# A change to a kernel

A Trainium2 kernel in raw Bass. Each change is traced through the code before it is run; then its result is given, and at the end why.

## The inputs

From the reference program:

~~~python
kernel_name = 'mk_seq_postln_d1_jaxref_r8_9eb48a'
~~~

The reference program's inputs, by name, type and shape:

~~~text
L0_attn_hidden_states: float32 [16, 256, 256]
L0_attn_qkv_w: float32 [6144, 256]
L0_attn_out_w: float32 [256, 2048]
L0_attn_gate_w: float32 [2048, 256]
L0_attn_norm_w: float32 [2048]
L0_ffn_gate_w: float32 [256, 64]
L0_ffn_bias: float32 [64]
L0_ffn_w_gate: float32 [64, 256, 96]
L0_ffn_w_up: float32 [64, 256, 96]
L0_ffn_w_down: float32 [64, 96, 256]
L0_ffn_ws_gate: float32 [256, 96]
L0_ffn_ws_up: float32 [256, 96]
L0_ffn_ws_down: float32 [96, 256]
~~~

## The kernel

This version passes the check below. Parts that the changes do not touch are left out, as marked.

~~~python
import concourse.bass as bass
from concourse import mybir
from contextlib import ExitStack
F32 = mybir.dt.float32
F16 = mybir.dt.float16
U32 = mybir.dt.uint32
ALU = mybir.AluOpType
ACT = mybir.ActivationFunctionType
P = 128
SEQS, T, HID = 16, 256, 256
TOK = SEQS * T
HEADS, HD = 32, 64
INNER = HEADS * HD
QH = 4
NQ = HEADS // QH
STEPS = SEQS * NQ
NT = T // P
NC = HID // P
QW, GW, OW = NC * 3 * 256, NC * 256, 2 * HID
# ... lines 20 to 22 left out
EXP, TOPK, GROUPS, TOPG, FF = 64, 6, 8, 4, 96
CAP = 2 * ((2 * 128) * TOPK // EXP)
ROUTE_SCALE = 2.5
PAIRS = EXP // 2
ROW = HID + EXP
TILES = EXP * CAP // P
KINDS = 3
BLOCK = 32
REST = CAP - BLOCK
NEG = -1e30
REGIONS = 2
FAR = 16384.0
RING = 21
# ... lines 36 to 42 stand in the diff
FACT = 4
KEPT = 10
UEV = 4
UNITS_AHEAD = 8
LAST = STEPS - 1
# ... lines 48 to 56 left out
    before = sum(len(split_ranges(i)) + 1 for i in range(quad))
    return before + part * len(split_ranges(quad)) // PARTS + 1
def experts_of(t):
    g, kind = t // KINDS, t % KINDS
# ... lines 61 to 67 left out
    for sem, v in waits:
# ... lines 69 to 71 left out
    def __init__(self, eng, sem, before, passed=None):
        self.eng, self.sem, self.before, self.n, self.passed = eng, sem, before, 0, passed
# ... lines 74 to 81 left out
def block_kernel(nc, x, xT, wprep, normw, decay, eye, tri, w_router, bias2, w_shared, w_shared_down,
# ... lines 83 to 92 left out
    with ExitStack() as ctx:
        def sb(name, shape, dt=F32):
            return ctx.enter_context(nc.sbuf_tensor(f"sb_{name}", shape, dt))
        def sem(name):
            return ctx.enter_context(nc.semaphore(name))
# ... lines 98 to 106 left out
        xn = sb("xn", [P, NT, HID])
        q32 = sb("q32", [P, 2, T])
        k32 = sb("k32", [P, 2, T])
        qh = [sb(f"qh{i}", [P, 2, T], F16) for i in range(2)]
# ... lines 111 to 113 left out
        v32 = sb("v32", [P, NT, QH * HD])
# ... lines 115 to 120 left out
        y32 = sb("y32", [P, 2 * T])
        yh = sb("yh", [P, 2 * T], F16)
        yl = sb("yl", [P, 2 * T], F16)
        sq = sb("sq", [P, 2 * T])
# ... lines 125 to 131 left out
        st6 = sb("st6", [P, 2, FIN, 6])
# ... lines 133 to 143 left out
        x1T = sb("x1T", [P, NC, T])
# ... lines 145 to 148 left out
        wsd = sb("wsd", [FF, HID])
        b2 = sb("b2", [P, NT, EXP])
        ident = sb("ident", [P, P])
# ... lines 152 to 179 left out
        slotc = sb("slotc", [EXP, 12 + 2 * TILES])
        pick_main, pick_rest = slotc[:, 0:4], slotc[:, 4:12]
        tile_main, tile_rest = slotc[:, 12:12 + TILES], slotc[:, 12 + TILES:12 + 2 * TILES]
        rowc = sb("rowc", [P, 2 * TILES + 8 * KINDS])
        region_less, dummy = rowc[:, 0:TILES], rowc[:, TILES:2 * TILES]
        onehot = rowc[:, 2 * TILES:2 * TILES + 8 * KINDS].rearrange("p (k n) -> p k n", k=KINDS)
        slotf = sb("slotf", [P, TILES])
        slotr = sb("slotr", [P, TILES])
        gathf = sb("gathf", [P, TILES])
        count_eq = sb("count_eq", [P, TILES])
        place = sb("place", [P, TILES])
        placed = sb("placed", [P, TILES])
        weight = sb("weight", [P, TILES])
        weights8 = sb("weights8", [P, 2, 8])
        gidx = sb("gidx", [P, TILES], U32)
        sidx = sb("sidx", [P, TILES], U32)
        zeros = sb("zeros", [P, HID])
        flat = stage[:, :, :].rearrange("p s n -> p (s n)")
        at = [0]
        def carve(parts, bufs, n):
            at.append(at[-1] + bufs * n)
# ... lines 201 to 208 stand in the diff
        mhT = [mhT[0][:, 0, :], mhT[0][:, 1, :], mhT[1][:, 0, :], mhT[1][:, 1, :]]
        ysb = [floats(a) for a in ql]
        mhs, mh = [a[:, :].bitcast(F32)[:, 0:2 * FF].rearrange("p (s n) -> p s n", s=2) for a in (yh, yl)]
        equal = [floats(a)[:, s * P:(s + 1) * P] for a in (*kh, *kl, *vh, *vl) for s in range(2)]
        equal += [a[:, s * P:(s + 1) * P] for a in (acc, xs) for s in range(4)]
        assert len(equal) == TILES
# ... lines 215 to 223 left out
        assert len(ring) == RING
# ... lines 225 to 228 left out
        y_last = x1T[:, :, :].rearrange("p c n -> p (c n)")
        yh_last, yl_last = [a[:, :, :].rearrange("p u n -> p (u n)") for a in (kh[0], kl[0])]
        sq_last = z[:, :, :].rearrange("p t n -> p (t n)")
        ring_gu = [s[:, 0:4 * NC * FF].rearrange("p (e c n) -> p e c n", e=2, c=NC) for s in ring]
        ring_d = [s[0:FF, 4 * NC * FF:PAIR_W].rearrange("p (e n) -> p e n", e=2) for s in ring]
# ... lines 234 to 238 left out
        def split_rows(b, kept, part):
            if kept:
                return xe[:, bass.ds((b - 1) * (2 * NC * T) + part * NC * T, NC * T)]
# ... lines 242 to 249 stand in the diff
        pS = ctx.enter_context(nc.psum_tensor("pS", [P, QH, 512], F32))
# ... lines 251 to 256 stand in the diff
        s_tri = sem("s_tri")
        s_nwin, s_nw = sem("s_nwin"), sem("s_nw")
        s_mhalf = sem("s_mhalf")
# ... lines 260 to 274 left out
        s_C = sem("s_C")
# ... lines 276 to 290 left out
        s_mask, s_w = sem("s_mask"), sem("s_w")
        s_wshh, s_wshl = sem("s_wshh"), sem("s_wshl")
        s_x1h, s_x1l = sem("s_x1h"), sem("s_x1l")
        s_x1s = sem("s_x1s")
        s_x1r = sem("s_x1r")
        s_un = sem("s_un")
        s_ugu, s_uact, s_ush = sem("s_ugu"), sem("s_uact"), sem("s_ush")
        s_udn, s_uev = sem("s_udn"), sem("s_uev")
        s_ust = [sem(f"s_ust{i}") for i in range(UEV)]
        s_cum, s_cume, s_car = sem("s_cum"), sem("s_cume"), sem("s_car")
        s_find = sem("s_find")
        s_rows = sem("s_rows")
        s_zero = sem("s_zero")
# ... lines 304 to 307 left out
        s_mT, s_xgT = sem("s_mT"), sem("s_xgT")
        s_mgu, s_mhs, s_mh = sem("s_mgu"), sem("s_mhs"), sem("s_mh")
        s_mht, s_mhT = sem("s_mht"), sem("s_mhT")
        s_md, s_wo = sem("s_md"), sem("s_wo")
        s_sc = [sem(f"s_sc{i}") for i in range(2)]
        s_idr = sem("s_idr")
        s_eq, s_place, s_sidx = sem("s_eq"), sem("s_place"), sem("s_sidx")
        s_ysb, s_mm = sem("s_ysb"), sem("s_mm")
        s_fl = [sem(f"s_fl{i}") for i in range(FINALS)]
        s_fp = sem("s_fp")
        s_fadd, s_fst, s_fag = sem("s_fadd"), sem("s_fst"), sem("s_fag")
        s_fv, s_frs, s_nm, s_fo, s_out = sem("s_fv"), sem("s_frs"), sem("s_nm"), sem("s_fo"), sem("s_out")
        block = ctx.enter_context(nc.Block())
        HALF = [(0, 64), (64, 128)]
        HALVES = [(0, T), (T, T + P)]
        def has(g):
            return not isinstance(g, int) or 0 <= g < STEPS
        def sequences(eng, step):
            for q in range(NQ):
                step(0, q)
            with eng.Fori(1, KEPT + 1) as b:
# ... lines 329 to 331 left out
                for q in range(NQ):
                    step(b, q)
            for q in range(NQ):
# ... lines 335 to 340 stand in the diff
            return whole_v[h % 2] if isinstance(h, int) and h < WHOLE else v32
        def behind(b):
            return not (isinstance(b, int) and b == 0)
        @block.sync
        def _(sp):
# ... lines 346 to 361 left out
            small = [(ident[:, :], eye), (triu32, tri), (wr[:, :, :], w_router), (b2[:, :, :], bias2),
                     (wsh, w_shared), (wsd[:, :], w_shared_down), (slotc[:, :], slot_consts), (rowc[:, :], row_consts)]
# ... lines 364 to 373 left out
            sp.dma_start(sums[UNITS_AHEAD * T:TOK, :].rearrange("(p r) m -> p r m", p=P),
                         zeros[:, :].unsqueeze(1).broadcast_to([P, (TOK - UNITS_AHEAD * T) // P, HID])).then_inc(s_zero, 16)
# ... lines 376 to 378 left out
            def load_tokens(b):
                sp.wait_ge(s_z, b)
                sp.dma_start(xn[:, :, :], x_t[bass.ds(b - 1, 1)].rearrange("o p t n -> (o p) t n")).then_inc(s_xn, 16)
            def store_x1(b):
                sp.wait_ge(s_x1, b)
                sp.dma_start(x1_t[bass.ds(b - 1, 1)].rearrange("o p t n -> (o p) t n"), xr[:, :, 0:HID]).then_inc(s_x1r, 16)
            def store_split(b):
                sp.wait_ge(s_x1l, b)
# ... lines 387 to 407 left out
            def load_pair(p):
                r = p % RING
                sp.dma_start(ring[r][:, 0:4 * NC * FF], w_experts[p]).then_inc(s_ring[p // 4], 16)
                sp.dma_start(ring[r][0:FF, 4 * NC * FF:PAIR_W], w_down[p]).then_inc(s_ring[p // 4], 16)
            def load_ahead(p):
                done = STEPS - NQ + last_quad(p) + 1
# ... lines 414 to 432 left out
            sp.wait_ge(s_C, STEPS - 1)
            load_pair(17)
            sp.wait_ge(s_D, STEPS)
# ... lines 436 to 439 left out
            sp.wait_ge(s_C, STEPS)
            sp.wait_ge(s_x1s, 16 * (SEQS - KEPT))
            for j in range(KEPT, SEQS - 1):
# ... lines 443 to 449 stand in the diff
                sp.wait_ge(s_sc[i], 16 * (TILES // 2))
            for c in range(FINALS):
                if c == 12:
                    sp.wait_ge(s_ugu, SEQS - 1)
                sp.dma_start(fin[c], regions[c]).then_inc(s_fl[c], 16)
            sp.wait_ge(s_out, 16 * FINALS)
        @block.tensor
        def _(pe):
            def group(dst, terms, **kw):
                for i, (a, m) in enumerate(terms):
                    last = nc.tensor.matmul(dst, a, m, start=(i == 0), stop=(i == len(terms) - 1), **kw)
                return last
# ... lines 462 to 467 left out
            def transposed(b, q, bank, cols):
                for u in range(2):
                    last = group(bank[:, u * T:(u + 1) * T],
# ... lines 471 to 476 left out
            def project_q(b, q, g):
# ... lines 478 to 481 left out
                transposed(b, q, pA, lambda c: c * 256).then_inc(s_q, 1)
            def project_k(b, q, g):
                weights_split(b, q, 1)
                wait(pe, s_ge, g)
                transposed(b, q, pB, lambda c: PART + c * 256).then_inc(s_k, 1)
# ... lines 487 to 494 left out
            def project_gate(b, q, g):
                weights_split(b, q, 3)
                pe.wait_ge(s_ke, g + 1)
                transposed(b, q, pB, lambda c: 3 * PART + c * 256).then_inc(s_g, 1)
# ... lines 499 to 511 left out
            def attention(q, h, bank=pC):
# ... lines 513 to 532 left out
                last.then_inc(s_C, 1)
# ... lines 534 to 549 left out
            def sum_squares(b, attended):
                bank_free(attended)
                pe.wait_ge(s_fold, b)
                for t in range(NT):
# ... lines 554 to 556 left out
                    last = group(pC[:, t:t + 1], [(s, ones[:, 0:1]) for s in squares])
                last.then_inc(s_ss, 1)
            def transpose_rows(b, attended):
                bank_free(attended)
                pe.wait_ge(s_x1, b)
                for t in range(NT):
                    for c in range(NC):
                        last = nc.tensor.transpose(pC[:, c * T + t * P:c * T + (t + 1) * P],
                                                   xr[:, t, c * P:(c + 1) * P], ident[:, :])
                last.then_inc(s_T, 1)
            def router(b, attended):
                bank_free(attended)
                pe.wait_ge(s_x1T, b)
                for t in range(NT):
                    last = group(pC[:, t * EXP:(t + 1) * EXP],
                                 [(x1T[:, c, t * P:(t + 1) * P], wr[:, c, :]) for c in range(NC)])
                last.then_inc(s_r, 1)
            def count(b, attended):
                bank_free(attended)
                pe.wait_ge(s_mask, b)
                nc.tensor.matmul(pC[:, 0:T], mask[:, 0:2, :], triu[:, 0:T], start=True, stop=False)
                nc.tensor.matmul(pC[:, P:T], mask[:, 1:3, :], triu[:, 0:P], start=False, stop=True).then_inc(s_cum, 1)
            def unit_gate_up(j):
                if j == 0:
                    pe.wait_ge(s_wshl, 1)
                    pe.wait_ge(s_ge, STEPS)
                if j == 1:
                    pe.wait_ge(s_Sm, 2 * STEPS)
                if j < KEPT:
                    pe.wait_ge(s_x1l, j + 1)
                elif j < SEQS - 1:
                    pe.wait_ge(s_un, 16 * (SEQS - 1 - KEPT))
# ... lines 589 to 595 stand in the diff
                                  for c in range(NC) for w, t in PASSES])
                last.then_inc(s_ugu, 1)
            def unit_down(j):
# ... lines 599 to 607 stand in the diff
                    pe.wait_ge(done, b)
            def step(b, q):
                g = b * NQ + q
                project_q(b, q, g)
# ... lines 612 to 633 left out
            def spread_ids(n):
                for i in range(EQB):
                    t = n * EQB + i
                    last = nc.tensor.matmul(pId[n][:, i * P:(i + 1) * P], slotf[:, t:t + 1].broadcast_to([P, P]), ident[:, :],
                                            start=True, stop=True)
                last.then_inc(s_idr, 1)
# ... lines 640 to 646 left out
            attention(NQ - 1, LAST, pA)
            unit_gate_up(0)
            output(SEQS, NQ - 2, LAST - 1)
            sum_squares(SEQS, STEPS)
            output(SEQS, NQ - 1, LAST)
            unit_gate_up(1)
            unit_down(0)
            unit_gate_up(2)
            transpose_rows(SEQS, STEPS)
            router(SEQS, STEPS)
            unit_down(1)
# ... lines 658 to 680 stand in the diff
                wait(pe, s_xgT, t - 1)
                pe.wait_ge(s_gath[r], 16 * (t // XRING + 1))
                for c in range(NC):
                    last = nc.tensor.transpose(pT[t % 2][:, c * P:(c + 1) * P], xg[:, r, c * P:(c + 1) * P], ident[:, :])
                last.then_inc(s_mT, 1)
            def gate_up(t):
                blocks = experts_of(t)
                pe.wait_ge(s_xgT, t + 1)
                pe.wait_ge(s_ring[t // KINDS], 4 * 32)
                wait(pe, s_mh, t - 1)
                parts = len(blocks[0])
                for c in range(NC):
                    for h in range(parts):
                        for j, b in enumerate(blocks):
                            at = slice(BLOCK * j, BLOCK * (j + 1))
                            last = nc.tensor.matmul(pH[t % 2][at, 0:2 * FF], xgT[t % KINDS + h][:, c, at],
                                                    ring_gu[b[h] // 2 % RING][:, b[h] % 2, c, :],
                                                    start=(c == 0 and h == 0), stop=(c == NC - 1 and h == parts - 1))
                last.then_inc(s_mgu, 1)
            def transpose_inner(t):
                if t == 0:
                    pe.wait_ge(s_eq, 2 * EQB)
                pe.wait_ge(s_mh, t + 1)
                wait(pe, s_mhT, t)
                nc.tensor.transpose(pHT[0:FF, 0:P], mh[:, t % 2, :], ident[:, :]).then_inc(s_mht, 1)
            def down(t):
# ... lines 707 to 710 left out
                for h in range(parts):
                    for j, b in enumerate(blocks):
                        at = slice(BLOCK * j, BLOCK * (j + 1))
                        last = nc.tensor.matmul(pDn[at, 0:HID], mhT[t % KINDS + h][:, at], ring_d[b[h] // 2 % RING][:, b[h] % 2, :],
                                                start=(h == 0), stop=(h == parts - 1))
                last.then_inc(s_md, 1)
            def merge(t):
                pe.wait_ge(s_eq, t + 1)
                pe.wait_ge(s_ysb, t + 1)
                wait(pe, s_wo, t)
                nc.tensor.matmul(pM[:, 0:HID], equal[t], ysb[t % 2], start=True, stop=True).then_inc(s_mm, 1)
            pe.wait_ge(s_uact, UNITS_AHEAD)
            pe.wait_ge(s_uev, UNITS_AHEAD)
            transpose_tokens(0)
            for p in range(TILES + 1):
                if p < TILES:
                    gate_up(p)
                if p >= 1:
# ... lines 729 to 749 stand in the diff
                i = Q % 2
                if Q > 0 and 0 in parts:
                    act.wait_ge(s_stage[i], 16 * (Q // 2 + 1))
                for n, (a, z_) in enumerate(split_ranges(Q)):
# ... lines 754 to 757 left out
                    nc.scalar.activation(Wv[:, 0, Q, a:z_], stage[:, i, a:z_], ACT.Copy, scale=W_SCALE).then_inc(s_wh, 1)
# ... lines 759 to 763 left out
                for u in range(2):
                    a = QW + GW + u * HID
                    last = nc.scalar.activation(Wo[:, 0, Q, u * HID:(u + 1) * HID], stage[:, i, a:a + HID],
                                                ACT.Copy, scale=nw[:, 2 * Q + u:2 * Q + u + 1])
                last.then_inc(s_wh, 1)
            def act_q(q, g):
# ... lines 770 to 772 left out
                bank = pA[:, :].rearrange("p (u n) -> p u n", u=2)
                nc.scalar.activation(q32[:, :, :], bank, ACT.Silu, scale=1 / W_SCALE)
            def high_q(q, g):
                bank = pA[:, :].rearrange("p (u n) -> p u n", u=2)
                nc.scalar.activation(qh[q % 2][:, :, :], bank, ACT.Silu, scale=1 / W_SCALE).then_inc(s_qe, 1)
            def act_k(q, g):
                act.wait_ge(s_k, g + 1)
                wait(act, s_kl, g)
                bank = pB[:, :].rearrange("p (u n) -> p u n", u=2)
                nc.scalar.activation(k32[:, :, :], bank, ACT.Silu, scale=1 / W_SCALE)
                nc.scalar.activation(kh[q % 2][:, :, :], bank, ACT.Silu, scale=1 / W_SCALE).then_inc(s_ke, 1)
            def act_v(q, g):
                act.wait_ge(s_v, g + 1)
                if isinstance(g, int) and g <= WHOLE:
                    wait(act, s_C, g - 1)
# ... lines 788 to 793 left out
            def high_v(q, g):
# ... lines 795 to 797 left out
                act.wait_ge(s_C, g - 1)
                nc.scalar.activation(vh[q % 2][:, :, :], v32[:, :, :], ACT.Copy).then_inc(s_vh, 1)
            def high_S(h, i):
# ... lines 801 to 803 left out
                act.wait_ge(s_C, h)
                a, z_ = HALVES[i]
                nc.scalar.activation(Sh[:, :, a:z_], S[:, :, a:z_], ACT.Copy).then_inc(s_Sh, 1)
            def act_gate(q, g):
                act.wait_ge(s_g, g + 1)
                wait(act, s_y, g - 1)
                nc.scalar.activation(gt[q % 2][:, :], pB[:, :], ACT.Tanh, scale=0.5 / W_SCALE).then_inc(s_ge, 1)
            def last_squares():
                act.wait_ge(s_y, STEPS)
                act.wait_ge(s_x1, SEQS - 1)
                nc.scalar.activation(sq_last, pA[:, :], ACT.Square).then_inc(s_sq, 1)
            def last_high_y():
                act.wait_ge(s_y, STEPS)
                nc.scalar.activation(yh_last, y_last, ACT.Copy).then_inc(s_yh, 1)
            def squares(h):
                act.wait_ge(s_y, h + 1)
                wait(act, s_acc, h)
                nc.scalar.activation(sq[:, :], pC[:, :], ACT.Square).then_inc(s_sq, 1)
            def high_y(h):
                act.wait_ge(s_y, h + 1)
                wait(act, s_D, h)
                nc.scalar.activation(yh[:, :], y32[:, :], ACT.Copy).then_inc(s_yh, 1)
# ... lines 826 to 832 stand in the diff
                act.wait_ge(s_udn, j + 1)
                wait(act, s_ust[j % UEV], 16 * (j // UEV))
# ... lines 835 to 847 stand in the diff
                act.wait_ge(s_x1r, 16 * b)
                for t in range(NT):
                    last = nc.scalar.activation(xr[:, t, 0:HID], z[:, t, :], ACT.Identity, scale=rstd2[:, t:t + 1], bias=nm1[:, t:t + 1])
                last.then_inc(s_x1, 1)
            def route_scores(b):
                act.wait_ge(s_th, b)
                nc.scalar.activation(sc[:, :, :], th[:, :, :], ACT.Copy, scale=0.5, bias=0.5).then_inc(s_sc01, 1)
            def running_counts(b):
                act.wait_ge(s_cum, b)
                act.wait_ge(s_car, b)
                nc.scalar.activation(cumb[:, 0:T], pC[0:EXP, 0:T], ACT.Identity, bias=carry[:, 0:1]).then_inc(s_cume, 1)
            def carry_counts(b):
                act.wait_ge(s_cume, b)
                nc.scalar.activation(carry[:, :], cumb[:, T - 1:T], ACT.Copy).then_inc(s_car, 1)
            def evacuate_x1(b, kept):
# ... lines 863 to 865 left out
                nc.scalar.activation(x1T[:, :, :].rearrange("p c n -> p (c n)"), pC[:, :], ACT.Copy)
                nc.scalar.activation(split_rows(b, kept, 0), pC[:, :], ACT.Copy).then_inc(s_x1T, 1)
            def last_x1():
                act.wait_ge(s_T, SEQS)
                nc.scalar.activation(x1T[:, :, :].rearrange("p c n -> p (c n)"), pC[:, :], ACT.Copy).then_inc(s_x1T, 1)
            def last_x1_high():
                act.wait_ge(s_x1T, SEQS)
                act.wait_ge(s_x1s, 16 * (SEQS - KEPT))
                nc.scalar.activation(x1hl[:, 0, :, :], x1T[:, :, :], ACT.Copy).then_inc(s_x1h, 1)
            def evacuate_router(b):
                act.wait_ge(s_r, b)
                nc.scalar.activation(th[:, :, :].rearrange("p t n -> p (t n)"), pC[:, 0:NT * EXP], ACT.Tanh,
                                     scale=0.5).then_inc(s_th, 1)
            def step(b, q, kept=False):
# ... lines 880 to 919 left out
                if isinstance(b, int) and b == 0 and q == NQ - 1:
                    act.wait_ge(s_const, 16 * 8)
                    nc.scalar.activation(wshh[:, :, :], wsh, ACT.Copy, scale=W_SCALE).then_inc(s_wshh, 1)
            act.wait_ge(s_xin, 16)
            nc.scalar.activation(xh[:, 0:NC * T], xs[:, :], ACT.Copy).then_inc(s_xh, 1)
# ... lines 925 to 932 left out
            unit_inner(0)
            unit_inner(1)
            unit_store(0)
            last_x1()
            unit_inner(2)
            evacuate_router(SEQS)
            route_scores(SEQS)
# ... lines 940 to 948 stand in the diff
            last_x1_high()
            unit_store(5)
            unit_inner(7)
            unit_store(6)
# ... lines 953 to 958 stand in the diff
                if kind < 2:
                    last = nc.scalar.activation(xgT[kind], bank, ACT.Copy)
                else:
                    for h in range(2):
                        to, at = [a.rearrange("p c (j h n) -> p c j h n", j=4, h=2)[:, :, :, h, :] for a in (xgT[kind + h], bank)]
                        last = nc.scalar.activation(to, at, ACT.Copy)
                last.then_inc(s_xgT, 1)
            def inner(t):
                act.wait_ge(s_mgu, t + 1)
                wait(act, s_mh, t - 1)
                nc.scalar.activation(mhs[:, t % 2, :], pH[t % 2][:, 0:FF], ACT.Silu).then_inc(s_mhs, 1)
            def evacuate_inner(t):
                act.wait_ge(s_mht, t + 1)
                wait(act, s_md, t + 1 - KINDS)
                kind = t % KINDS
                if kind < 2:
                    last = nc.scalar.activation(mhT[kind], pHT[0:FF, 0:P], ACT.Copy)
                else:
                    for h in range(2):
                        to, at = [a.rearrange("p (j h n) -> p j h n", j=4, h=2)[:, :, h, :] for a in (mhT[kind + h], pHT[0:FF, 0:P])]
                        last = nc.scalar.activation(to, at, ACT.Copy)
                last.then_inc(s_mhT, 1)
            def weighted(t):
                act.wait_ge(s_md, t + 1)
                wait(act, s_mm, t - 1)
                nc.scalar.activation(ysb[t % 2], pDn[:, 0:HID], ACT.Copy, scale=weight[:, t:t + 1]).then_inc(s_ysb, 1)
            evacuate(0)
            for p in range(TILES + 1):
                if p < TILES:
                    inner(p)
                if p >= 1:
                    weighted(p - 1)
                if p + 1 < TILES:
# ... lines 992 to 1014 stand in the diff
                i = Q % 2
                for n, (a, z_) in enumerate(split_ranges(Q)):
                    if n not in parts:
                        continue
                    dve.wait_ge(s_wh, parts_split(Q, 0) + n)
                    nc.vector.scalar_tensor_tensor(Wv[:, 1, Q, a:z_], stage[:, i, a:z_], W_SCALE, Wv[:, 0, Q, a:z_],
                                                   ALU.mult, ALU.subtract).then_inc(s_wl, 1)
# ... lines 1022 to 1024 left out
                for u in range(2):
                    a = QW + GW + u * HID
                    cols = slice(u * HID, (u + 1) * HID)
                    last = nc.vector.scalar_tensor_tensor(Wo[:, 1, Q, cols], stage[:, i, a:a + HID],
                                                          nw[:, 2 * Q + u:2 * Q + u + 1], Wo[:, 0, Q, cols],
                                                          ALU.mult, ALU.subtract)
                last.then_inc(s_wl, 1)
            def gate(q, h):
                dve.wait_ge(s_C, h + 1)
                dve.wait_ge(s_ge, h + 1)
                wait(dve, s_yl, h)
                nc.vector.scalar_tensor_tensor(y32[:, :], gt[q % 2][:, :], 1.0, pC[:, :], ALU.add, ALU.mult).then_inc(s_y, 1)
            def last_gate():
                dve.wait_ge(s_C, STEPS)
                dve.wait_ge(s_ge, STEPS)
                nc.vector.scalar_tensor_tensor(y_last, gt[LAST % 2][:, :], 1.0, pA[:, :], ALU.add, ALU.mult).then_inc(s_y, 1)
            def last_low_y():
                dve.wait_ge(s_yh, STEPS)
                nc.vector.tensor_tensor(yl_last, y_last, yh_last, ALU.subtract).then_inc(s_yl, 1)
            def low_y(h):
                dve.wait_ge(s_yh, h + 1)
                nc.vector.tensor_tensor(yl[:, :], y32[:, :], yh[:, :], ALU.subtract).then_inc(s_yl, 1)
            def low_q(q, g):
                dve.wait_ge(s_qe, g + 1)
                nc.vector.tensor_tensor(ql[q % 2][:, :, :], q32[:, :, :], qh[q % 2][:, :, :], ALU.subtract).then_inc(s_ql, 1)
# ... lines 1050 to 1052 left out
            def decayed(b, q, h, part):
                if part == 0:
# ... lines 1055 to 1057 left out
                    if isinstance(h, int) and h <= WHOLE:
                        wait(dve, s_C, h - 1)
# ... lines 1060 to 1063 left out
                nc.vector.tensor_tensor(scores_at(h)[:, :, a:z_], pS[:, :, a:z_], d[:, :, 0:z_ - a], ALU.mult).then_inc(s_Sm, 1)
# ... lines 1065 to 1069 left out
            def norm_sums(b):
                f = (2 * W_SCALE) ** 2
                dve.wait_ge(s_ss, b)
                nc.vector.tensor_scalar(ssv[:, :], pC[:, 0:NT], f / INNER, f * EPS, ALU.mult, ALU.add).then_inc(s_sse, 1)
# ... lines 1074 to 1092 left out
            def variance(b):
                norm["chain"].ready()
                nc.vector.tensor_scalar(vv[:, 0:NT], mv[:, 0:NT, 1], EPS, None, ALU.add).then_inc(s_var, 1)
                assert norm["chain"].n == LN1_LINKS
            def shift(b):
                dve.wait_ge(s_rstd2, b)
                nc.vector.scalar_tensor_tensor(nm1[:, :], mv[:, 0:NT, 0], -1.0, rstd2[:, 0:NT], ALU.mult, ALU.mult).then_inc(s_nm1, 1)
# ... lines 1100 to 1158 left out
            def weigh_selected(b):
                dve.wait_ge(s_mask, b)
                dve.wait_ge(s_sc01, b)
                for t in range(NT):
                    last = nc.vector.scalar_tensor_tensor(wsel[:, t, :], mask[:, t, :], 1.0, sc[:, t, :], ALU.mult, ALU.mult,
# ... lines 1164 to 1168 left out
            def weigh_rows(b):
                route["chain"].ready()
                for t in range(NT):
                    last = nc.vector.tensor_scalar(xr[:, t, HID:ROW], wsel[:, t, :], wrec[:, t:t + 1], ROUTE_SCALE,
                                                   ALU.mult, ALU.mult)
                last.then_inc(s_w, 1)
                assert route["chain"].n == ROUTE_LINKS, route["chain"].n
            def low_x1(b, kept):
# ... lines 1177 to 1182 stand in the diff
            def search(b, part):
                if part == 0:
                    wait_apart(dve, s_dve_passed, (s_cume, b))
# ... lines 1186 to 1193 left out
            def slots_missing(b):
                route["slots"].ready()
                route["slots"].link(nc.vector.tensor_scalar(pen[:, :], foundf[:, :], float(T), FAR, ALU.is_ge, ALU.mult))
            def slots_tokens(b):
                route["slots"].ready()
                route["slots"].link(nc.vector.scalar_tensor_tensor(cand[:, :], foundf[:, :], first[:, 0:1], pen[:, :], ALU.add, ALU.add))
            def slots_filled(b):
                route["slots"].ready()
                nc.vector.tensor_tensor(ids[:, 0:CAP], ids[:, 0:CAP], cand[:, :], ALU.min)
                route["slots"].link(nc.vector.tensor_scalar(first[:, :], first[:, :], float(T), None, ALU.add))
                assert route["slots"].n == FIND_LINKS, route["slots"].n
            def step(b, q, kept=False):
                g = b * NQ + q
                closing = q == NQ - 1 and not (isinstance(b, int) and b == SEQS - 1)
                if isinstance(b, int) and b == 0 and q == NQ - 1:
# ... lines 1209 to 1212 left out
                    nc.vector.tensor_scalar(b2[:, :, :], b2[:, :, :], 0.5, None, ALU.add)
# ... lines 1214 to 1306 left out
            nc.vector.tensor_scalar(nw[:, :], nw[:, :], W_SCALE, None, ALU.mult).then_inc(s_nw, 1)
# ... lines 1308 to 1354 left out
            for dst, at, z_, n, pick in ((cand_main, 0, BLOCK, 4, pick_main), (cand_rest, BLOCK, CAP, 8, pick_rest)):
                shape = [EXP, n, z_ - at]
                last = nc.vector.tensor_tensor(dst[:, :].rearrange("e (l s) -> e l s", l=n), ids[:, at:z_].unsqueeze(1).broadcast_to(shape),
                                               pick.unsqueeze(2).broadcast_to(shape), ALU.mult)
# ... lines 1359 to 1361 left out
            nc.vector.tensor_copy(slotf[:, :], pC[:, 0:TILES])
            chain.link(nc.vector.tensor_scalar(gathf[:, :], pC[:, 0:TILES], float(TOK - 1), None, ALU.min))
            chain.ready()
            nc.vector.tensor_copy(gidx[:, :], gathf[:, :]).then_inc(s_idx, 1)
            chain.link(nc.vector.tensor_tensor(slotr[:, :], slotf[:, :], region_less, ALU.add))
            def find_equals(t, rows):
                nc.vector.scalar_tensor_tensor(equal[t], rows, slotf[:, t:t + 1], triu[:, 0:P], ALU.is_equal, ALU.mult,
                                               accum_out=count_eq[:, t:t + 1]).then_inc(s_eq, 1)
            def place_rows(n):
                a, z_ = n * EQB, (n + 1) * EQB
                dve.wait_ge(s_eq, z_)
                nc.vector.scalar_tensor_tensor(place[:, a:z_], count_eq[:, a:z_], FAR, slotr[:, a:z_], ALU.mult, ALU.add).then_inc(s_place, 1)
# ... lines 1374 to 1377 left out
            def spread_equals(n):
                dve.wait_ge(s_idr, n + 1)
                if n == 0:
                    chain.ready()
# ... lines 1382 to 1390 stand in the diff
                    dve.wait_ge(s_sc[t % 2], 16 * (t // 2 + 1 - OUTBUF // 2))
                nc.vector.tensor_copy(wo[:, t % OUTBUF, :], pM[:, 0:HID]).then_inc(s_wo, 1)
            for p in range(TILES + 1):
                if p < TILES:
                    dve.wait_ge(s_mhs, p + 1)
                    wait(dve, s_mht, p - 1)
                    at = HID + p // KINDS * 8
                    nc.vector.scalar_tensor_tensor(weights8[:, p % 2, :], xg[:, p % XRING, at:at + 8], 1.0, onehot[:, p % KINDS, :],
                                                   ALU.mult, ALU.mult, accum_out=weight[:, p:p + 1])
# ... lines 1400 to 1412 stand in the diff
                    dve.wait_ge(s_fst, c)
                    if i >= FACT:
                        dve.wait_ge(s_fo, i + 1 - FACT)
                    for k in range(FIN):
                        last = nc.vector.bn_aggr(fmv[:, i % FACT, k, :], st6[:, i % 2, k, :])
                    last.then_inc(s_fag, 1)
                if c >= 2:
                    i = (c - 2) % FACT
                    dve.wait_ge(s_frs, c - 1)
                    nc.vector.scalar_tensor_tensor(nmr[:, i, :], fmv[:, i, :, 0], -1.0, frs[:, i, :],
                                                   ALU.mult, ALU.mult).then_inc(s_nm, 1)
                if 1 <= c <= FINALS:
# ... lines 1425 to 1433 stand in the diff
            def split_tokens(b):
                at = (b % 2) * (NC * T)
                waits = [(s_xin, 16 * (b + 1))]
# ... lines 1437 to 1442 left out
            def low_v(q, g):
# ... lines 1444 to 1446 left out
                pool.wait_ge(s_C, g - 1)
                nc.gpsimd.tensor_tensor(vl[q % 2][:, :, :], v32[:, :, :], vh[q % 2][:, :, :], ALU.subtract).then_inc(s_vl, 1)
            def add_squares(b, q, h):
                if q == 0:
                    wait_apart(pool, s_pool_passed, (s_sq, h + 1), (s_ss, b))
                    nc.gpsimd.tensor_copy(acc[:, :], sq[:, :]).then_inc(s_acc, 1)
                else:
                    pool.wait_ge(s_sq, h + 1)
                    wait(pool, s_acc, h)
                    nc.gpsimd.tensor_tensor(acc[:, :], acc[:, :], sq[:, :], ALU.add).then_inc(s_acc, 1)
                if q == NQ - 1:
                    pool.wait_ge(s_acc, h + 1)
                    nc.gpsimd.tensor_tensor(acc[:, 0:T], acc[:, 0:T], acc[:, T:2 * T], ALU.add).then_inc(s_fold, 1)
            def unit_product(j):
                pool.wait_ge(s_uact, j + 1)
                nc.gpsimd.tensor_tensor(us[0:FF, j % 2, :], us[0:FF, j % 2, :], uu[0:FF, j % 2, :], ALU.mult).then_inc(s_ush, 1)
# ... lines 1463 to 1477 left out
            sequences(pool, step)
            pool.wait_ge(s_sq, LAST)
            pool.wait_ge(s_acc, LAST - 1)
# ... lines 1481 to 1495 stand in the diff
                wait(pool, s_mh, p + 1 - XRING)
                nc.gpsimd.indirect_dma_start(xg[:, r, :], None, grows[:, :],
                                             bass.IndirectOffsetOnAxis(ap=gidx[:, p:p + 1], axis=0)).then_inc(s_gath[r], 16)
            def scatter(p):
                pool.wait_ge(s_sidx, p // EQB + 1)
                pool.wait_ge(s_wo, p + 1)
                wait(pool, s_sc[p % 2], 16 * (p // 2))
                nc.gpsimd.indirect_dma_start(sums[:, :], bass.IndirectOffsetOnAxis(ap=sidx[:, p:p + 1], axis=0),
                                             wo[:, p % OUTBUF, :], None, compute_op=ALU.add).then_inc(s_sc[p % 2], 16)
            pool.wait_ge(s_idx, 1)
            pool.wait_ge(s_ugu, 5)
# ... lines 1507 to 1511 left out
            for i, done in enumerate(s_ust):
                pool.wait_ge(done, 16 * len(range(i, UNITS_AHEAD, UEV)))
            for p in range(TILES):
# ... lines 1515 to 1532 stand in the diff
    import numpy as np
    import concourse.bacc as bacc
    from concourse.bass_utils import run_bass_kernel_spmd
    a = {k: np.asarray(v) for k, v in inputs.items()}
    x = np.ascontiguousarray(a["L0_attn_hidden_states"]).reshape(TOK, HID)
    qkv = a["L0_attn_qkv_w"].reshape(NQ, QH, 3, HD, NC, P).transpose(0, 5, 2, 4, 1, 3).reshape(NQ, P, QW)
    gate = a["L0_attn_gate_w"].reshape(NQ, QH * HD, NC, P).transpose(0, 3, 2, 1).reshape(NQ, P, GW)
    wout = a["L0_attn_out_w"].reshape(HID, NQ, 2, P).transpose(1, 3, 2, 0).reshape(NQ, P, OW)
# ... lines 1541 to 1547 left out
    t = np.arange(TILES)
    r = np.arange(P)
    slot_consts = np.concatenate([e[:, None] % 4 == np.arange(4)[None, :], e[:, None] % 8 == np.arange(8)[None, :],
                                  e[:, None] // 4 == (t // KINDS * 2 + t % KINDS - 99 * (t % KINDS == 2))[None, :],
                                  e[:, None] // 8 == (t // KINDS - 99 * (t % KINDS < 2))[None, :]], axis=1).astype(np.float32)
    mine = [r // BLOCK, 4 + r // BLOCK, r // REST]
    row_consts = np.concatenate([np.broadcast_to((TOK * (t % REGIONS) - FAR)[None, :], (P, TILES)),
                                 REGIONS * TOK + P * (t % REGIONS)[None, :] + r[:, None]] +
                                [m[:, None] == np.arange(8)[None, :] for m in mine], axis=1).astype(np.float32)
    by_chunk = lambda w: w.reshape(NC, P, -1).transpose(1, 0, 2)
    gu = np.stack([a["L0_ffn_w_gate"], a["L0_ffn_w_up"]], axis=1).reshape(PAIRS, 2, 2, NC, P, FF)
# ... lines 1559 to 1582 left out
~~~

## The check

Each version is built for the chip and then run in the instruction-level simulator with its race detector on. The run must end, and the outputs must be finite and agree with the reference within bounds. A version can fail by a data race, a semaphore race, a deadlock, NaN or inf, wrong values, a read of memory that it has not written, or a refusal by the build. The simulator fills memory that was never written with NaN and refuses most reads of bytes that still belong to an earlier tile. The race detector takes semaphore waits and drains, with what follows from them, as order. Queue order serves between TensorE's matmuls and transposes, except in the row-tile case below; on another engine it does not order a compute instruction's write after an earlier compute instruction's read, whatever the distance. It also counts as data races, when nothing orders them, two engines on one PSUM bank and 32-partition quadrant, reads included; two matmuls from different row tiles of one tiling mode into one bank and quadrant; and two Pool instructions in which different Q7 cores both read or both write the same 16 partitions, the cores being counted from each operand's start partition. A wait on an engine's compute instruction covers its earlier compute instructions. Most reads of SBUF or PSUM bytes last written under another tensor's name are refused, padding included.

## Change 1, to the kernel above

~~~diff
--- before.py
+++ after.py
@@ -36,7 +36,7 @@
 XRING = 8
 AHEAD = 8
 EQB = 4
-OUTBUF = 4
+OUTBUF = 6
 PAIR_W = 2 * 2 * NC * FF + 2 * HID
 FIN = 2
 FINALS = TOK // P // FIN
@@ -201,8 +201,7 @@
             return flat[0:parts, at[-2]:at[-1]].rearrange("p (s n) -> p s n", s=bufs)
         xg = carve(P, XRING, ROW)
         wo = carve(P, OUTBUF, HID)
-        xgT = carve(P, 2, NC * P)
-        xgT = [xgT[:, 0, :], xgT[:, 1, :]] + [v32[:, t, :] for t in range(NT)]
+        xgT = [x1T[:, t, :] for t in range(NC)] + [v32[:, t, :] for t in range(NT)]
         xgT = [a.rearrange("p (c n) -> p c n", c=NC) for a in xgT]
         floats = lambda a: a[:, :, :].rearrange("p u n -> p (u n)").bitcast(F32)
         mhT = [floats(a)[0:FF, :].rearrange("p (s n) -> p s n", s=2) for a in (qh[0], qh[1])]
@@ -242,8 +241,6 @@
             return x1hl[:, part, :, :].rearrange("p c n -> p (c n)")
         us, uu = q32, k32
         ue = [xh[:, :].bitcast(F32), xl[:, :].bitcast(F32), gt[0][:, :], gt[1][:, :]]
-        late_sh = [y32[:, :], sq[:, :]] + [a[:, :, :].rearrange("p t n -> p (t n)") for a in (z, xn)] + ue
-        late_sh = [a.rearrange("p (k n) -> p k n", k=FIN) for a in late_sh]
         CHUNK = REGIONS * FIN * HID
         fin = [W32[:, i * CHUNK:(i + 1) * CHUNK].rearrange("p (r k n) -> p r k n", r=REGIONS, k=FIN) for i in range(FINALS)]
         pA, pB, pC, pO = [ctx.enter_context(nc.psum_tensor(n, [P, 512], F32)) for n in ("pA", "pB", "pC", "pO")]
@@ -251,6 +248,8 @@
         pT, pH, pHT, pDn, pM = [pA, pS[:, 0, :]], [pB, pS[:, 1, :]], pC, pS[:, 2, :], pS[:, 3, :]
         pId = [pO, pC, pO, pO, pO, pO]
         pGU, pUD = [pB, pS[:, 0, :]], [pS[:, 2, :], pS[:, 3, :]]
+        pLateGU = [pA, pO]
+        pLate = [pB, pC] + [pS[:, i, :] for i in range(4)] + [pA, pO]
         s_dve_passed, s_pool_passed = sem("s_dve_passed"), sem("s_pool_passed")
         s_const = sem("s_const")
         s_init = sem("s_init")
@@ -335,6 +334,10 @@
                 step(SEQS - 1, q)
         def whole(h):
             return isinstance(h, int) and (h < WHOLE or h == LAST)
+        def whole_rows(c, k):
+            if c >= UNITS_AHEAD:
+                return pLate[c - UNITS_AHEAD][:, k * HID:(k + 1) * HID]
+            return fin[c][:, 0, k, :]
         def scores_at(h):
             return S_last if isinstance(h, int) and h == LAST else whole_S[h % 2] if whole(h) else S
         def values_at(h):
@@ -443,7 +446,7 @@
                 load_unit(j)
             store_rows(SEQS)
             for p in range(RING, PAIRS):
-                sp.wait_ge(s_md, KINDS * ((p - RING) // 4 + 1))
+                sp.wait_ge(s_md, max(KINDS * ((p - RING) // 4 + 1), p - 18))
                 load_pair(p)
             regions = sums[0:REGIONS * TOK, :].rearrange("(r c p k) n -> c p r k n", r=REGIONS, p=P, k=FIN)
             for i in range(2):
@@ -589,7 +592,7 @@
                 else:
                     pe.wait_ge(s_x1l, SEQS)
                 wait(pe, s_uact, j - 1)
-                bank = pGU[j % 2]
+                bank = (pGU if j < UNITS_AHEAD else pLateGU)[j % 2]
                 for s in range(2):
                     last = group(bank[0:FF, s * T:(s + 1) * T],
                                  [((wshh, wshl)[w][:, c, s * FF:(s + 1) * FF], units[j][:, t, c, :])
@@ -599,9 +602,22 @@
                 pe.wait_ge(s_ush, j + 1)
                 wait(pe, s_uev, j - 1)
                 for t in range(NT):
-                    tokens_of = slice(t * P, (t + 1) * P) if j < UNITS_AHEAD else slice(t, T, FIN)
-                    last = group(pUD[j % 2][:, t * HID:(t + 1) * HID], [(us[0:FF, j % 2, tokens_of], wsd[:, :])])
+                    last = group(pUD[j % 2][:, t * HID:(t + 1) * HID], [(us[0:FF, j % 2, t * P:(t + 1) * P], wsd[:, :])])
                 last.then_inc(s_udn, 1)
+            def late_down(j):
+                pe.wait_ge(s_ush, j + 1)
+                pe.wait_ge(s_uact, j + 1)
+                for k in range(FIN):
+                    last = nc.tensor.matmul(pLate[j - UNITS_AHEAD][:, k * HID:(k + 1) * HID], us[0:FF, j % 2, k:T:FIN], wsd[:, :],
+                                            start=True, stop=False, skip_group_check=True)
+                last.then_inc(s_udn, 1)
+            def add_sums(c):
+                pe.wait_ge(s_fl[c], 16)
+                for k in range(FIN):
+                    for r in range(REGIONS):
+                        last = nc.tensor.matmul(pLate[c - UNITS_AHEAD][:, k * HID:(k + 1) * HID], ident[:, :], fin[c][:, r, k, :],
+                                                start=False, stop=(r == REGIONS - 1), skip_group_check=True)
+                last.then_inc(s_fp, 1)
             def bank_of_attention(b, q):
                 done = {3: s_sse, 4: s_x1T, 5: s_th, 7: s_cume}.get(q)
                 if behind(b) and done is not None:
@@ -658,23 +674,21 @@
             unit_gate_up(3)
             unit_down(2)
             unit_gate_up(4)
-            unit_down(3)
             pe.wait_ge(s_th, SEQS)
             count(SEQS, STEPS)
+            unit_down(3)
             unit_gate_up(5)
             unit_down(4)
             unit_gate_up(6)
+            unit_down(5)
             pe.wait_ge(s_ids, 1)
             nc.tensor.matmul(pC[:, 0:TILES], cand_main[:, :], tile_main, start=True, stop=False)
             nc.tensor.matmul(pC[:, 0:TILES], cand_rest[:, :], tile_rest, start=False, stop=True).then_inc(s_idp, 1)
+            unit_gate_up(7)
             pe.wait_ge(s_idx, 1)
             spread_ids(0)
+            unit_down(6)
             spread_ids(1)
-            unit_down(5)
-            unit_gate_up(7)
-            unit_down(6)
-            pe.wait_ge(s_eq, EQB)
-            spread_ids(2)
             unit_down(7)
             def transpose_tokens(t):
                 r = t % XRING
@@ -729,21 +743,25 @@
                     down(p - 1)
                 if p + 1 < TILES:
                     transpose_tokens(p + 1)
-                n = p + 3
+                n = p + 2
                 if n < TILES // EQB:
-                    pe.wait_ge(s_eq, n * EQB)
+                    pe.wait_ge(s_eq, (n - 1) * EQB)
                     spread_ids(n)
                 if p < TILES:
                     transpose_inner(p)
                 if p >= 1:
                     merge(p - 1)
+            pe.wait_ge(s_xgT, TILES)
             pe.wait_ge(s_mh, TILES)
+            pe.wait_ge(s_eq, TILES)
             pe.wait_ge(s_wo, TILES)
             unit_gate_up(UNITS_AHEAD)
             for j in range(UNITS_AHEAD, SEQS):
                 if j + 1 < SEQS:
                     unit_gate_up(j + 1)
-                unit_down(j)
+                late_down(j)
+            for c in range(UNITS_AHEAD, FINALS):
+                add_sums(c)
         @block.scalar
         def _(act):
             def split_weights(Q, parts=range(PARTS + 1)):
@@ -826,7 +844,7 @@
             def unit_inner(j):
                 act.wait_ge(s_ugu, j + 1)
                 wait(act, s_udn, j - 1)
-                bank = pGU[j % 2]
+                bank = (pGU if j < UNITS_AHEAD else pLateGU)[j % 2]
                 nc.scalar.activation(us[0:FF, j % 2, :], bank[0:FF, 0:T], ACT.Silu, scale=1 / W_SCALE)
                 nc.scalar.activation(uu[0:FF, j % 2, :], bank[0:FF, T:2 * T], ACT.Copy, scale=1 / W_SCALE).then_inc(s_uact, 1)
             def unit_store(j):
@@ -835,13 +853,6 @@
                 nc.scalar.activation(ue[j % UEV], pUD[j % 2][:, :], ACT.Copy).then_inc(s_uev, 1)
                 act.wait_ge(s_uev, j + 1)
                 act.dma_start(shared_t[j], ue[j % UEV].rearrange("p (t n) -> p t n", t=NT)).then_inc(s_ust[j % UEV], 16)
-            def unit_keep(j):
-                act.wait_ge(s_udn, j + 1)
-                if j == UNITS_AHEAD:
-                    for i in range(UEV):
-                        act.wait_ge(s_ust[i], 16 * (UNITS_AHEAD // UEV))
-                nc.scalar.activation(late_sh[j - UNITS_AHEAD], pUD[j % 2][:, :].rearrange("p (k n) -> p k n", k=FIN),
-                                     ACT.Copy).then_inc(s_uev, 1)
             def normed(b):
                 act.wait_ge(s_nm1, b)
                 act.wait_ge(s_rows, 16 * b)
@@ -940,9 +951,9 @@
             unit_store(1)
             unit_inner(3)
             unit_store(2)
+            running_counts(SEQS)
             unit_inner(4)
             unit_store(3)
-            running_counts(SEQS)
             unit_inner(5)
             unit_store(4)
             unit_inner(6)
@@ -953,6 +964,8 @@
             unit_store(7)
             def evacuate(t):
                 act.wait_ge(s_mT, t + 1)
+                if t == 0:
+                    act.wait_ge(s_x1l, SEQS)
                 wait(act, s_mgu, t + 1 - KINDS)
                 kind = t % KINDS
                 bank = pT[t % 2][:, 0:NC * P].rearrange("p (c n) -> p c n", c=NC)
@@ -992,23 +1005,16 @@
                     evacuate(p + 1)
                 if p < TILES:
                     evacuate_inner(p)
-            unit_inner(UNITS_AHEAD)
-            for j in range(UNITS_AHEAD, UNITS_AHEAD + 4):
-                unit_inner(j + 1)
-                unit_keep(j)
+            for j in range(UNITS_AHEAD, SEQS):
+                unit_inner(j)
             for c in range(FINALS):
                 act.wait_ge(s_nm, c + 1)
                 for k in range(FIN):
-                    last = nc.scalar.activation(fin[c][:, 1, k, :], fin[c][:, 0, k, :], ACT.Identity,
+                    last = nc.scalar.activation(fin[c][:, 1, k, :], whole_rows(c, k), ACT.Identity,
                                                 scale=frs[:, c % FACT, k:k + 1], bias=nmr[:, c % FACT, k:k + 1])
                 last.then_inc(s_fo, 1)
                 act.wait_ge(s_fo, c + 1)
                 act.dma_start(out_t[c], fin[c][:, 1, :, :]).then_inc(s_out, 16)
-                j = UNITS_AHEAD + 4 + c
-                if j + 1 < SEQS:
-                    unit_inner(j + 1)
-                if j < SEQS:
-                    unit_keep(j)
         @block.vector
         def _(dve):
             def split_weights(Q, parts=range(PARTS + 1)):
@@ -1177,6 +1183,9 @@
                 dve.wait_ge(s_x1T, b)
                 nc.vector.tensor_tensor(split_rows(b, kept, 1), x1T[:, :, :].rearrange("p c n -> p (c n)"), split_rows(b, kept, 0),
                                         ALU.subtract).then_inc(s_x1l, 1)
+            def unit_product(j):
+                dve.wait_ge(s_uact, j + 1)
+                nc.vector.tensor_tensor(us[0:FF, j % 2, :], us[0:FF, j % 2, :], uu[0:FF, j % 2, :], ALU.mult).then_inc(s_ush, 1)
             def last_low_x1():
                 dve.wait_ge(s_x1h, 1)
                 nc.vector.tensor_tensor(x1hl[:, 1, :, :], x1T[:, :, :], x1hl[:, 0, :, :], ALU.subtract).then_inc(s_x1l, 1)
@@ -1382,9 +1391,10 @@
                 for i in range(EQB):
                     find_equals(n * EQB + i, pId[n][:, i * P:(i + 1) * P])
                 place_rows(n)
-            for n in range(3):
-                spread_equals(n)
             last_low_x1()
+            spread_equals(0)
+            unit_product(UNITS_AHEAD - 1)
+            spread_equals(1)
             def evacuate(t):
                 dve.wait_ge(s_mm, t + 1)
                 if t >= OUTBUF:
@@ -1400,13 +1410,13 @@
                     nc.vector.tensor_tensor(mh[:, p % 2, :], mhs[:, p % 2, :], pH[p % 2][:, FF:2 * FF], ALU.mult).then_inc(s_mh, 1)
                 if p >= 1:
                     evacuate(p - 1)
-                if p + 3 < TILES // EQB:
-                    spread_equals(p + 3)
+                if p + 2 < TILES // EQB:
+                    spread_equals(p + 2)
+            for j in range(UNITS_AHEAD, UNITS_AHEAD + 4):
+                unit_product(j)
             for c in range(FINALS + 2):
-                if c < FINALS:
+                if c < UNITS_AHEAD:
                     dve.wait_ge(s_fl[c], 16)
-                    if c >= UNITS_AHEAD:
-                        dve.wait_ge(s_fp, c - UNITS_AHEAD + 1)
                     nc.vector.tensor_tensor(fin[c][:, 0, :, :], fin[c][:, 0, :, :], fin[c][:, 1, :, :], ALU.add).then_inc(s_fadd, 1)
                 if 1 <= c <= FINALS:
                     i = c - 1
@@ -1425,9 +1435,12 @@
                     dve.wait_ge(s_fag, c)
                     nc.vector.tensor_scalar(vv[:, :], fmv[:, (c - 1) % FACT, :, 1], EPS, None, ALU.add).then_inc(s_fv, 1)
                 if c < FINALS:
-                    dve.wait_ge(s_fadd, c + 1)
+                    if c < UNITS_AHEAD:
+                        dve.wait_ge(s_fadd, c + 1)
+                    else:
+                        dve.wait_ge(s_fp, c - UNITS_AHEAD + 1)
                     for k in range(FIN):
-                        last = nc.vector.bn_stats(st6[:, c % 2, k, :], fin[c][:, 0, k, :])
+                        last = nc.vector.bn_stats(st6[:, c % 2, k, :], whole_rows(c, k))
                     last.then_inc(s_fst, 1)
         @block.gpsimd
         def _(pool):
@@ -1481,15 +1494,15 @@
             nc.gpsimd.tensor_tensor(acc[:, :], acc[:, :], sq[:, :], ALU.add).then_inc(s_acc, 1)
             pool.wait_ge(s_acc, LAST)
             nc.gpsimd.tensor_tensor(acc[:, 0:T], acc[:, 0:T], acc[:, T:2 * T], ALU.add).then_inc(s_fold, 1)
+            pool.wait_ge(s_C, STEPS)
+            nc.gpsimd.memset(v32[:, :, :], 0.0)
+            nc.gpsimd.memset(floats(qh[1])[0:FF, :], 0.0)
             pool.wait_ge(s_sse, SEQS)
             nc.gpsimd.tensor_tensor(rstd1[:, :], ssv[:, :], mhalf[:, 0:NT], ALU.pow).then_inc(s_rstd1, 1)
             unit_product(0)
             pool.wait_ge(s_var, SEQS)
             nc.gpsimd.tensor_tensor(rstd2[:, 0:NT], vv[:, 0:NT], mhalf[:, 0:NT], ALU.pow).then_inc(s_rstd2, 1)
-            pool.wait_ge(s_C, STEPS)
-            nc.gpsimd.memset(v32[:, :, :], 0.0)
-            nc.gpsimd.memset(floats(qh[1])[0:FF, :], 0.0)
-            for j in range(1, UNITS_AHEAD):
+            for j in range(1, UNITS_AHEAD - 1):
                 unit_product(j)
             def gather(p):
                 r = p % XRING
@@ -1515,18 +1528,14 @@
                 if p + AHEAD < TILES:
                     gather(p + AHEAD)
                 scatter(p)
-            for j in range(UNITS_AHEAD, UNITS_AHEAD + 5):
-                unit_product(j)
+            unit_product(UNITS_AHEAD + 4)
+            unit_product(UNITS_AHEAD + 5)
             for c in range(FINALS + 2):
-                if UNITS_AHEAD <= c < FINALS:
-                    pool.wait_ge(s_fl[c], 16)
-                    pool.wait_ge(s_uev, c + 1)
-                    nc.gpsimd.tensor_tensor(fin[c][:, 1, :, :], fin[c][:, 1, :, :], late_sh[c - UNITS_AHEAD], ALU.add).then_inc(s_fp, 1)
                 if c >= 2:
                     i = c - 2
                     pool.wait_ge(s_fv, i + 1)
                     nc.gpsimd.tensor_tensor(frs[:, i % FACT, :], vv[:, :], mhalf[:, :], ALU.pow).then_inc(s_frs, 1)
-                    j = UNITS_AHEAD + 5 + i
+                    j = UNITS_AHEAD + 6 + i
                     if j < SEQS:
                         unit_product(j)
 def kernel(**inputs):
~~~

### Trace

1. Hunks in diff order.
   - `OUTBUF` 4→6; `wo` holds 6 slots.
   - `xgT[0:2]` leaves `stage` for `x1T`. `late_sh` is removed.
   - New `pLateGU = [pA, pO]`, new `pLate` (8 banks), new `whole_rows`.
   - SP load wait becomes `max(..., p - 18)`.
   - PE: `pLateGU` for late gate/up, new `late_down` and `add_sums`, a reordered tail, `spread_ids(n)` now at `n = p + 2` with `s_eq >= (n-1)*EQB`.
   - ACT: late bank choice, `unit_keep` removed, `running_counts` earlier, an `s_x1l` wait in `evacuate(0)`.
   - DVE: its own `unit_product`, for j = 7 and 8..11; `spread_equals` moved; `fin` adds only for c < 8.
   - Pool: products 0..6 and 12..15, moved memsets, late sums removed.

2. Space of `stage`. CAP = 2*(256*6//64) = 48, TILES = 24, ROW = 320. Before: 8*320 + 4*256 + 2*256 = 4096 floats. After: 2560 + 6*256 = 4096. Equal.

3. `xgT` in `x1T`. Could evacuate(0) overwrite x1T while it is read? The readers are the router matmul, `last_x1_high` and `last_low_x1`. The router is behind `s_r` in `evacuate_router`, earlier on ACT; `last_x1_high` signals `s_x1h`, on which `last_low_x1` waits before its `s_x1l`. `act.wait_ge(s_x1l, SEQS)` closes all three.

4. `wo` with 6 slots. For t = 6, DVE waits `s_sc[0] >= 16*(3+1-3) = 16`, so scatter 0 is done and slot 0 is free. For t = 23, slot 5 was last used by t = 17, the ninth odd scatter; the wait is 16*(11+1-3) = 144 on `s_sc[1]`. Exact.

5. SP loads. The last pair, p = 31, waits max(9, 13) = 13 on `s_md`; tiles using the last ring group start at t = 21, so no cycle forms. For p = 21..30 the maximum is not below the old value, so slot reuse is no looser.

6. Reordered tail. `count` needs `s_mask` and `s_th`, then `running_counts` runs before unit_inner(4); PE has already issued gate_up(4), so no cycle. `last_low_x1` on DVE needs `s_x1h`, which ACT reaches after inners whose PE work stands before `spread_ids(0)`. `s_C >= STEPS` before the Pool memsets comes from the last attention, which needs none of the later Pool work.

7. `s_ush` now has two incrementing engines. Must product 6 (Pool) precede product 7 (DVE)? Pool's product 6 waits `s_uact >= 7`. DVE's product 7 waits `s_uact >= 8`, from unit_inner(7). That inner waits `s_udn >= 6`, so only downs 0..5 and products 0..5 are known finished. DVE's earlier work, `spread_equals(0)`, waits `s_idr >= 1`, from `spread_ids(0)`, which PE issues before unit_down(6). `last_low_x1` waits on `s_x1h`, from ACT. None of these includes Pool product 6.
   PE's unit_down(6) waits `s_ush >= 7`. With products 0..5 counted (6), the seventh increment can be Pool's product 6 or DVE's product 7. gate_up(7) is already issued before unit_down(6), so both can be pending. The wait can be met by either, and when DVE's comes first the matmul reads `us[0]` while Pool multiplies it. The printed lines do not close this.

8. The late products repeat it. DVE ends with product 11, Pool begins with product 12. unit_inner(12) waits `s_udn >= 11`, so downs 0..10 and hence `s_ush >= 11`. PE issues gate_up(12) before late_down(11), whose wait is `s_ush >= 12`. Pool's product 12 can supply that count before DVE's product 11. The extra `pe.wait_ge(s_uact, j + 1)` orders ACT's reads and writes, not the product.

9. `spread_ids` in the loop. `pId` is pO for n = 0, 2, 3, 4, 5. n = 2 at p = 0 waits `s_eq >= 4`: group 0 has left pO, good. n = 3 at p = 1 waits `s_eq >= 8`, covering groups 0 and 1, but pO holds group 2, which needs 12. Does another wait cover it? DVE runs mh(0), then spread_equals(2), then mh(1). At p = 1 PE has not yet waited for `s_mh >= 2`: that is in transpose_inner(1), after `spread_ids(3)`. gate_up(1) has `s_mh` value 0, and transpose_tokens(2) waits for ACT and a gather. Some of down's lines are left out. On the printed lines, PE writes pO beside DVE's reads of it: a data race, later than step 7's.

10. `late_down` bits. Each of the two k halves of one bank starts with `start=True`. The Trainium skill's PSUM page states that such a matmul clears the written bits of the whole 2 KiB bank on the quadrants it writes. The k = 1 matmul therefore clears columns 0..255. `add_sums` for k = 0 starts with `start=False` on clear bits and overwrites the shared-expert result. The second region then adds. Half of each late chunk loses its shared part: wrong values, seen only when outputs are compared.

11. Banks at the end. Late gate/up in pA and pO start after `s_xgT`, `s_eq` and `s_wo` reach TILES, so ACT's reads of the transposes and DVE's finds there are over. late_down(14) writes pA after `s_uact >= 15`, so inner(14) has read it. pO likewise for 15. `fin[c][:, 1]` is overwritten by ACT after `s_nm`, which follows `s_fp` and hence the `add_sums` read.

12. Weighing. Three faults stand: the ambiguous `s_ush` wait at unit_down(6), repeated at late_down(11), the unprotected pO reuse from p = 1 on, and cleared accumulation bits in late_down. The first is met earliest and holds irrespective of timing, because no printed chain orders products 6 and 7. The forecast is a semaphore race on `s_ush`; the pO data race is the nearest alternative, with wrong values behind both.

Verdict before the run: it fails with a semaphore race (chance of passing: 4 in 100).

### Result

The version failed with a semaphore race.

~~~text
SemaphoreRace: DVE (I-20187) increments semaphore 172:s_ush from 7 to 8 and is not ordered after PE (I-16215)'s wait for it >= 7, which can be met by Pool (I-20925) (incremented it to 7) and also by this update: on hardware the wait may pass after either.
~~~

## Trying a fix

Step 7 found this fault: Pool's I-20925 is product 6, the PE wait for 7 is unit_down(6)'s, and DVE's I-20187 is product 7, raising s_ush from 7 to 8. The handover in step 8, the count in step 9 and the flags in step 10 are mended too.

~~~diff
--- before.py
+++ after.py
@@ -610,5 +610,5 @@
                 for k in range(FIN):
                     last = nc.tensor.matmul(pLate[j - UNITS_AHEAD][:, k * HID:(k + 1) * HID], us[0:FF, j % 2, k:T:FIN], wsd[:, :],
-                                            start=True, stop=False, skip_group_check=True)
+                                            start=(k == 0), stop=False, skip_group_check=True)
                 last.then_inc(s_udn, 1)
             def add_sums(c):
@@ -746,5 +746,5 @@
                 n = p + 2
                 if n < TILES // EQB:
-                    pe.wait_ge(s_eq, (n - 1) * EQB)
+                    pe.wait_ge(s_eq, n * EQB)
                     spread_ids(n)
                 if p < TILES:
@@ -1394,4 +1394,5 @@
             last_low_x1()
             spread_equals(0)
+            dve.wait_ge(s_ush, UNITS_AHEAD - 1)
             unit_product(UNITS_AHEAD - 1)
             spread_equals(1)
@@ -1529,4 +1530,5 @@
                     gather(p + AHEAD)
                 scatter(p)
+            pool.wait_ge(s_ush, UNITS_AHEAD + 4)
             unit_product(UNITS_AHEAD + 4)
             unit_product(UNITS_AHEAD + 5)
~~~

DVE's increment to 8 now follows Pool's seven, and Pool's product 12 follows DVE's product 11. The wait n * EQB covers the previous pO group, which DVE reaches without later PE work, so no cycle appears. One start per late bank lets k = 1 overwrite on clear bits and keeps the bits of k = 0. The main risk is another hidden fault among the reordered calls or left-out lines; a pass is likely. Chance of passing: 77 in 100.

The patched version passed the check.

The run confirms that the four edits together pass; it was not made on a chip. The two waits on `s_ush` cure the semaphore race by ordering the handover in both directions. They give up the overlap of product 6 on Pool with product 7 on DVE, and of 11 with 12. The wait `n * EQB` and `start=(k == 0)` rest on the code, since no run tested either alone. No further place shows this slip.

## Why change 1 failed

A counted wait must not be satisfiable by either of two unordered updates: where each increment adds 1, as here, every increment that it does not count has to be ordered after the wait, or after the increments that it counts. Before the change Pool made every product in turn, so the count named the product.

A chip would be harmed if DVE came first (not run): PE could read `us[0]` before Pool's product was complete.

The trace in hindsight. Step 7 decided it, with the right wait, the right value and the right two engines.

Step 8 finds the same ambiguity at `late_down(11)`. The message names only one pair, but the patched version also orders the second, with `pool.wait_ge(s_ush, UNITS_AHEAD + 4)`.

Step 9's argument that the reuse of pO is unprotected follows from the printed lines, though it noted left-out lines in `down`; with `n * EQB` the wait for n = 3 is 12, the count that group 2 needs. Step 10's cleared bits follow from the flags, and `start=(k == 0)` keeps them. The first run stopped on the semaphore and the second had all four edits, so neither shows what these two faults would do alone.

Step 7's waits are printed apart from the body of the helper `wait` and some lines of DVE's queue before product 7, and the message shows that none of these puts DVE's increment after PE's wait.

To carry over. When a change moves some of a series of increments of 1 to a second engine on the same semaphore, check for each counted wait that every later increment from the other engine is ordered after it, or after the increments that the wait counts; otherwise the count no longer names one producer.
